# Third buffer for the expert-FFN tile pipeline (xsT, hidden PSUM bank, hT), with the last rank counts moved to another PSUM bank and the tile loops reordered

A Trainium2 kernel in raw Bass, reviewed for correctness before it was run.

## The reference

~~~python
import numpy as np
import jax
import jax.numpy as jnp
def _softmax(x, axis=-1):
    return jax.nn.softmax(x, axis=axis)
def _gelu(x):
    return jax.nn.gelu(x, approximate=True)
def _silu(x):
    return jax.nn.silu(x)
def _sigmoid(x):
    return jax.nn.sigmoid(x)
def _layernorm(x, axis=-1, eps=1e-05):
    m = jnp.mean(x, axis=axis, keepdims=True)
    v = jnp.var(x, axis=axis, keepdims=True)
    return (x - m) / jnp.sqrt(v + eps)
def _scatter_add(tgt, idx, src, axis=0):
    return tgt.at[idx].add(src)
def _segment_sum(src, seg, n):
    return jax.ops.segment_sum(src, seg, n)
kernel_name = 'mk_seq_postln_d1_jaxref_r8_e687d2'
def setup_inputs(seed: int=0):
    np.random.seed(seed)
    _w = jnp.asarray
    def _L0_attn_setup():
        import jax, jax.numpy as jnp
        import numpy as np
        DIM = 128
        HEADS = 16
        HEAD_DIM = DIM // HEADS
        FEAT = 32
        B, N = (4, 512)
        def _elu1(x):
            return jnp.where(x > 0, x + 1.0, jnp.exp(x))
        key = jax.random.key(seed)
        k_x, k_qkv, k_proj, k_wo, k_bo = jax.random.split(key, 5)
        x = jax.random.normal(k_x, (B, N, DIM), dtype=jnp.float32)
        w_qkv = jax.random.normal(k_qkv, (DIM, 3 * DIM), dtype=jnp.float32) * (1.0 / np.sqrt(DIM))
        proj_matrix = jax.random.normal(k_proj, (HEADS, HEAD_DIM, FEAT), dtype=jnp.float32) * (1.0 / np.sqrt(HEAD_DIM))
        w_out = jax.random.normal(k_wo, (DIM, DIM), dtype=jnp.float32) * (1.0 / np.sqrt(DIM))
        b_out = jax.random.normal(k_bo, (DIM,), dtype=jnp.float32) * 0.01
        return {'x': x, 'w_qkv': w_qkv, 'proj_matrix': proj_matrix, 'w_out': w_out, 'b_out': b_out}
    _L0_attn_in = _L0_attn_setup()
    def _L0_ffn_setup():
        import jax, jax.numpy as jnp
        import numpy as np
        B, S, H, F, E = (4, 256, 128, 512, 8)
        key = jax.random.key(seed)
        ks = jax.random.split(key, 8)
        s = 1.0 / np.sqrt(H)
        sf = 1.0 / np.sqrt(F)
        return {'x': jax.random.normal(ks[0], (B, S, H), jnp.float32), 'wr': jax.random.uniform(ks[1], (H, E), jnp.float32, -s, s), 'br': jax.random.uniform(ks[2], (E,), jnp.float32, -s, s), 'w1': jax.random.uniform(ks[3], (E, H, F), jnp.float32, -s, s), 'b1': jax.random.uniform(ks[4], (E, F), jnp.float32, -s, s), 'w2': jax.random.uniform(ks[5], (E, F, H), jnp.float32, -sf, sf), 'b2': jax.random.uniform(ks[6], (E, H), jnp.float32, -sf, sf)}
    _L0_ffn_in = _L0_ffn_setup()
    _d = {'L0_attn_x': _L0_attn_in['x'], 'L0_attn_w_qkv': _L0_attn_in['w_qkv'], 'L0_attn_proj_matrix': _L0_attn_in['proj_matrix'], 'L0_attn_w_out': _L0_attn_in['w_out'], 'L0_attn_b_out': _L0_attn_in['b_out'], 'L0_ffn_wr': _L0_ffn_in['wr'], 'L0_ffn_br': _L0_ffn_in['br'], 'L0_ffn_w1': _L0_ffn_in['w1'], 'L0_ffn_b1': _L0_ffn_in['b1'], 'L0_ffn_w2': _L0_ffn_in['w2'], 'L0_ffn_b2': _L0_ffn_in['b2']}
    _x0 = _d['L0_attn_x']
    _d['L0_attn_x'] = jax.random.normal(jax.random.fold_in(jax.random.key(seed), 1), (4, 1024, 128), dtype=_x0.dtype)
    del _x0
    return _d
def reference(L0_attn_x, L0_attn_w_qkv, L0_attn_proj_matrix, L0_attn_w_out, L0_attn_b_out, L0_ffn_wr, L0_ffn_br, L0_ffn_w1, L0_ffn_b1, L0_ffn_w2, L0_ffn_b2):
    def _L0_attn_ref(x, w_qkv, proj_matrix, w_out, b_out):
        import jax, jax.numpy as jnp
        import numpy as np
        DIM = 128
        HEADS = 16
        HEAD_DIM = DIM // HEADS
        FEAT = 32
        B, N = (4, 512)
        def _elu1(x):
            return jnp.where(x > 0, x + 1.0, jnp.exp(x))
        b, n, d = x.shape
        h, hd = (HEADS, HEAD_DIM)
        qkv = x @ w_qkv
        q, k, v = jnp.split(qkv, 3, axis=-1)
        to_heads = lambda t: t.reshape(b, n, h, hd).transpose(0, 2, 1, 3)
        q, k, v = (to_heads(q), to_heads(k), to_heads(v))
        q_proj = _elu1(jnp.einsum('bhnd,hdf->bhnf', q, proj_matrix))
        k_proj = _elu1(jnp.einsum('bhnd,hdf->bhnf', k, proj_matrix))
        kv = jnp.einsum('bhnf,bhnd->bhfd', k_proj, v)
        attn = jnp.einsum('bhnf,bhfd->bhnd', q_proj, kv)
        k_sum = k_proj.sum(axis=2)
        z = 1.0 / (jnp.einsum('bhnf,bhf->bhn', q_proj, k_sum) + 1e-08)
        attn = attn * z[..., None]
        out = attn.transpose(0, 2, 1, 3).reshape(b, n, d)
        return out @ w_out + b_out
    def _L0_ffn_ref(x, wr, br, w1, b1, w2, b2):
        import jax, jax.numpy as jnp
        import numpy as np
        B, S, H, F, E = (4, 256, 128, 512, 8)
        scores = jnp.einsum('bsh,he->bse', x, wr) + br
        expert_id = jnp.argmax(scores, axis=-1)
        h = jnp.einsum('bsh,ehf->ebsf', x, w1) + b1[:, None, None, :]
        h = jax.nn.gelu(h, approximate=False)
        y = jnp.einsum('ebsf,efh->ebsh', h, w2) + b2[:, None, None, :]
        one_hot = jax.nn.one_hot(expert_id, E, dtype=x.dtype)
        out = jnp.einsum('ebsh,bse->bsh', y, one_hot)
        return out
    x = L0_attn_x
    x = _layernorm(x + _L0_attn_ref(x, L0_attn_w_qkv, L0_attn_proj_matrix, L0_attn_w_out, L0_attn_b_out), axis=-1)
    x = _layernorm(x + _L0_ffn_ref(x, L0_ffn_wr, L0_ffn_br, L0_ffn_w1, L0_ffn_b1, L0_ffn_w2, L0_ffn_b2), axis=-1)
    return x
_drawn_inputs = setup_inputs
def setup_inputs(seed=0):
    import zlib
    import numpy as np
    out = dict(_drawn_inputs(seed))
    spreads = {}
    factors = {'L0_ffn_b1': 3.144}
    for name, (base, spread) in spreads.items():
        noise = np.random.default_rng([zlib.crc32(name.encode()), seed]).standard_normal(out[name].shape)
        drawn = base * np.exp(spread * noise) if base else spread * noise
        out[name] = jnp.asarray(drawn.astype(out[name].dtype))
    for name, factor in factors.items():
        out[name] = (out[name] * factor).astype(out[name].dtype)
    return out
~~~

## The kernel before

This version passed the check below.

Parts that the change does not touch are left out, as marked.

~~~python
from contextlib import ExitStack
import concourse.bass as bass
from concourse import mybir
F32 = mybir.dt.float32
F32R = mybir.dt.float32r
BF16 = mybir.dt.bfloat16
I32 = mybir.dt.int32
ALU = mybir.AluOpType
ACT = mybir.ActivationFunctionType
AX = mybir.AxisListType
ENG = mybir.EngineType
P = 128
LN_EPS = 1e-5
DEN_EPS = 1e-8
def build(nc, x, w_qkv, proj, w_out, b_out, wr, br, w1, b1, w2, b2, out):
    B, N, D = x.shape
    H, HD, F = proj.shape
    E, _, FF = w1.shape
    T = B * N // P
    TB = N // P
    GT = 4
    G = T // GT
    NF = H * F
    C = NF // P
    HC = H // C
    CD = HC * HD
    FC = FF // P
    NT = T + E - 1
    CAP = B * N + P
    RW = D + 4
    NO_TOKEN = 1 << 20
# ... lines 32 to 35 left out
    sorted_rows = nc.dram_tensor("sorted_rows", [E * CAP, RW], F32, kind="Internal").ap()
    ctx = ExitStack()
    with ctx:
        def sb(name, shape, dt=F32):
            return ctx.enter_context(nc.sbuf_tensor(name, shape, dt))
        def sem(name):
            return ctx.enter_context(nc.semaphore(name))
        pair = [ctx.enter_context(nc.psum_tensor(f"pair{i}", [P, 1024], F32)) for i in range(3)]
        bank = [pair[i // 2][:, (i % 2) * 512:(i % 2 + 1) * 512] for i in range(6)]
        bank += [ctx.enter_context(nc.psum_tensor(f"bank{i}", [P, 512], F32)) for i in range(6, 8)]
        ident = sb("ident", [P, P])
# ... lines 47 to 70 left out
        WB = 6
        w1_slot = sb("w1_slot", [P, WB, FF])
        WX = FF + D + FC
        w2_sb = sb("w2_sb", [P, E * WX])
        w2_parts = w2_sb[:, :].rearrange("p (e x) -> p e x", e=E)
        b1_rows = sb("b1_rows", [E * FC, P])
        minus_half = sb("minus_half", [P, GT])
        region = sb("region", [P, E])
# ... lines 79 to 81 left out
        KB = 4
        kfeat = sb("kfeat", [P, KB, NF])
        VB = 2 * GT
# ... lines 85 to 89 left out
        QB = 4
        XR = 4
        qexp = sb("qexp", [P, QB, 512])
        qfeat = sb("qfeat", [P, 2, C, 512])
        den_inv = sb("den_inv", [P, 2, 512])
        newton = sb("newton", [P, 512])
# ... lines 96 to 108 left out
        tops_so_far = sb("tops_so_far", [P, GT, E])
        same_tile = sb("same_tile", [P, GT, E])
        onehot = sb("onehot", [P, GT + 1, E], BF16)
        next_row = sb("next_row", [P, E])
        row_of = sb("row_of", [P, GT, E])
        row_pick = sb("row_pick", [P, GT, E])
        dest = sb("dest", [P, XR, GT], I32)
        used_i = sb("used_i", [1, E], I32)
        tiles_i = sb("tiles_i", [1, E], I32)
        tiles_f = sb("tiles_f", [1, E])
        ones_e = sb("ones_e", [1, E])
        first_tiles = sb("first_tiles", [1, E])
        left = sb("left", [1, E])
        kept = sb("kept", [1, E - 1])
        base = sb("base", [1, 1])
        tiles_end = sb("tiles_end", [1, E + 1])
        second_end = sb("second_end", [1, E + 1])
        second_tiles = sb("second_tiles", [1, E])
        both_tiles = sb("both_tiles", [1, E])
        jump = sb("jump", [1, E - 1])
        tile_no = sb("tile_no", [1, NT])
        past = sb("past", [1, NT, E - 1])
        past_jump = sb("past_jump", [1, NT, E - 1])
        t_expert = sb("t_expert", [1, NT])
        t_jump = sb("t_jump", [1, NT])
        t_row = sb("t_row", [1, NT])
        row_tab = sb("row_tab", [1, NT], I32)
        w_tab = sb("w_tab", [1, NT], I32)
        e_tab = sb("e_tab", [1, NT], I32)
        PR = 8
        PC = 3
        NPF = E * CAP // (P * PR * PC)
        assert NPF * P * PR * PC == E * CAP
        pad_rows = sb("pad_rows", [P, PR, RW])
        XS = 13
        xs = sb("xs", [P, XS, RW])
        xs_more = x_all[:, :, :].rearrange("p t d -> p (t d)")[:, 0:(NT - XS) * RW].rearrange("p (t w) -> p t w", w=RW)
        xsT = sb("xsT", [P, 2, P])
        stats3 = sb("stats3", [P, 6])
        mv3 = sb("mv3", [P, NT, 2])
        ve3 = sb("ve3", [P, NT])
        rstd3 = sb("rstd3", [P, NT])
        ln_eps = sb("ln_eps", [P, 1])
        log3 = sb("log3", [P, 3])
        inv3 = sb("inv3", [P, 3])
        var_inv = sb("var_inv", [P, 3])
        half_less = sb("half_less", [P, 3])
        w_in = sem("w_in")
        proj_in = sem("proj_in")
        wr_in = sem("wr_in")
        wout_in = sem("wout_in")
        const_in = sem("const_in")
        w1_loaded = [sem(f"w1_loaded{i}") for i in range(WB)]
        b1_in = sem("b1_in")
        b1_turned = sem("b1_turned")
        b1_ready = sem("b1_ready")
        ffn_in = sem("ffn_in")
        zeroed = sem("zeroed")
        ones_ready = sem("ones_ready")
        ident_ready = sem("ident_ready")
        mask_ready = sem("mask_ready")
        pool_consts = sem("pool_consts")
        pads_ready = sem("pads_ready")
        w_turned = sem("w_turned")
        w_turn_kept = sem("w_turn_kept")
        proj_ready = sem("proj_ready")
        w_feat_pre = sem("w_feat_pre")
        w_high = sem("w_high")
        w_low = sem("w_low")
        wr_mean = sem("wr_mean")
        wr_mid_ready = sem("wr_mid_ready")
        wr_high = sem("wr_high")
        wr_low = sem("wr_low")
        wout_turned = sem("wout_turned")
        woutT_ready = sem("woutT_ready")
# ... lines 184 to 238 left out
        xs_turned = sem("xs_turned")
        xsT_ready = sem("xsT_ready")
        hid_pre = sem("hid_pre")
        hT_ready = sem("hT_ready")
        y_pre = sem("y_pre")
        yx_ready = sem("yx_ready")
        res3_ready = sem("res3_ready")
# ... lines 246 to 249 left out
        log3_ready = sem("log3_ready")
        inv3_ready = sem("inv3_ready")
        root_step = sem("root_step")
        y_ready = sem("y_ready")
        stored = sem("stored")
        TAB_E, TAB_A, TAB_B, TAB_C = 8, 14, 33, 49
        def reach(eng, s, count):
            if not isinstance(count, int) or count > 0:
                eng.wait_ge(s, count)
        def offset(eng, kind, table, t, most, first=TAB_A):
            if t == 0:
                eng.wait_ge(tab_step, first)
            if t == NA:
                eng.wait_ge(tab_step, TAB_B)
            if t == NB:
                eng.wait_ge(tab_step, TAB_C)
            return nc.values_load(table[0:1, t:t + 1], engines=(kind,), min_val=0, max_val=most,
                                  skip_runtime_bounds_check_because="made on the chip from counts that add up")
        def product(out, weights, moving, spans, start=True):
            for w, m in ((0, 0), (0, 1), (1, 0)):
                for to, of in spans:
                    last = nc.tensor.matmul(out[:, to], weights[:, w, :], moving[:, m, of], start=(start and w + m == 0), stop=(w == 1))
            return last
        HALF = NF // 2
        UT, UB = T // 2, TB // 2
        def pair_sums(u):
            return u - (u + 1) // UB if u > 0 else 0
        def summed(u):
            return u % UB < UB - 1
        kv_spans = [(slice(0, HALF), slice(0, HALF)), (slice(512, 512 + HALF + D + E), slice(HALF, NF + D + E))]
        keys = [pair[i][:, :].rearrange("p (a f) -> p a f", a=2)[:, :, 0:HALF] for i in range(3)]
        values = [pair[i][:, 512 + HALF:512 + HALF + D + E] for i in range(3)]
        kvT_part = [pair[i][:, HALF:512] for i in range(3)]
        kv_bank, xT_bank = bank[6], bank[7]
        def kvT_pair(b):
            return ((b + 1) * TB + 4) % 3 if b < B - 1 else 2
        kexp = qexp
        hT = qfeat[:, 0, 2:4, :]
        q_bank = [bank[7], bank[0], bank[1], bank[2]]
        num_bank, den_bank = bank[3], bank[6]
        o_tiles = pair[2][:, :].rearrange("p (a f) -> p a f", a=2)[:, :, 0:2 * (D + E)].rearrange("p a (i f) -> p a i f", i=2)
        def rank_slots(g):
            return bank[5 if g < G - 3 else 7][:, 384:384 + (GT + 1) * E]
        xs_bank, h_bank, y_bank = bank[0], [bank[1], bank[2]], [bank[3], bank[6], bank[4], bank[5]]
        GA, GB = 4, 6
        NA, NB = [-((E * (P - 1) - g * GT * P) // P) for g in (GA, GB)]
        assert NA < XS < NB < NT and (NT - XS) * RW <= T * D and (NB - XS) * RW <= 2 * GT * D
        BATCHES = [range(i, i + 4) for i in range(0, 20, 4)] + [range(i, i + 3) for i in range(20, 29, 3)] + [range(29, 31), range(31, 33), range(33, 36)]
        ALONE = BATCHES[-1][-1] + 1
        assert ALONE == NT - 3
        LAST_OF = {tiles[-1]: j for j, tiles in enumerate(BATCHES)}
        BATCH_OF = {t: j for j, tiles in enumerate(BATCHES) for t in tiles}
        LAST_ROWS = len(BATCHES[-1])
        NORMALISED_IN = {s: (s - 5,) for s in range(5, 24)}
        NORMALISED_IN |= {24: (19, 20), 25: (21,), 26: (22,), 27: (23,), 28: (24,), 29: (25,), 30: (26,), 31: (27,), 32: (28, 29),
                          33: (30,), 34: (31,), 35: (32,)}
        POWER_BEFORE = {2: 1, 6: 2, 10: 3, 14: 4, 17: 5, 21: 6, 24: 7, 26: 8, 28: 9, 32: 10}
        assert sorted(t for tiles in NORMALISED_IN.values() for t in tiles) == list(range(ALONE - LAST_ROWS))
        assert all(LAST_OF[BATCHES[BATCH_OF[t]][-1]] == BATCH_OF[t] and BATCHES[BATCH_OF[t]][-1] < s
                   for s, tiles in NORMALISED_IN.items() for t in tiles)
        def row_slot(t):
            return xs[:, t, :] if t < XS else xs_more[:, t - XS, :]
        block = ctx.enter_context(nc.Block())
        @block.sync
        def _(sp):
            def load_x(g):
                sp.dma_start(x_all[:, g * GT:(g + 1) * GT, :], x_groups[g]).then_inc(x_loaded[g], 16)
            sp.dma_start(wqkv_sb[:, :], w_qkv).then_inc(w_in, 16)
            sp.dma_start(proj_sb[:, :], proj.rearrange("h d f -> (h d) f")).then_inc(proj_in, 16)
            sp.dma_start(wr_sb[:, :], wr).then_inc(wr_in, 16)
            load_x(0)
            sp.dma_start(wout_sb[:, 0:D], w_out).then_inc(wout_in, 16)
            sp.dma_start(bout_col[:, :], b_out.rearrange("(d a) -> d a", a=1)).then_inc(wout_in, 16)
            sp.dma_start(b1_rows[:, :], b1.rearrange("e (c p) -> (e c) p", p=P)).then_inc(b1_in, 16)
            load_x(1)
            sp.dma_start(bout_sb[:, :], b_out.rearrange("(a d) -> a d", a=1).to_broadcast([P, D])).then_inc(const_in, 16)
            sp.dma_start(br_sb[:, :], br.rearrange("(a d) -> a d", a=1).to_broadcast([P, E])).then_inc(const_in, 16)
            for g in range(2, G):
                load_x(g)
            empty_rows = sorted_rows.rearrange("(p n c r) w -> n p c (r w)", n=NPF, c=PC, r=PR)
            def prefill(n):
# ... lines 331 to 333 left out
            for n in range(NPF):
                prefill(n)
            for c in range(FC):
                sp.dma_start(w2_parts[:, :, c * D:(c + 1) * D], w2[:, c * P:(c + 1) * P, :].rearrange("e p h -> p e h")
                             ).then_inc(ffn_in, 16)
# ... lines 339 to 344 left out
            def load_weights(t):
                reach(sp, hid_pre, t - WB + 1)
                at = offset(sp, ENG.SP, e_tab, t, (E - 1) * FF, TAB_E)
                sp.dma_start(w1_slot[:, t % WB, :], w1_pieces[bass.ds(at, FF), :].rearrange("(p c) d -> p (c d)", c=FC)
                             ).then_inc(w1_loaded[t % WB], 16)
            for t in range(4):
                load_weights(t)
            for i in range(XR):
                sp.wait_ge(scattered[i], 16 * GT * len(range(i, GA, XR)))
            for t in range(4):
                load_rows(t)
            for t in range(4, WB):
                load_weights(t)
            for t in range(4, NA):
                load_rows(t)
            for t in range(WB, NA + 2):
                load_weights(t)
            for i in range(XR):
# ... lines 363 to 507 left out
        def _(pe):
            mm = nc.tensor.matmul
            def keep_awake(n):
                for _ in range(n):
                    mm(bank[5][:, :], ones_bf[:, :], share[:, :].to_broadcast([P, 512]), start=True, stop=True)
            pe.wait_ge(ones_ready, 1)
            keep_awake(4)
            pe.wait_ge(ident_ready, 1)
            pe.wait_ge(w_in, 16)
            for i in range(2):
                nc.tensor.transpose(bank[0][:, i * P:(i + 1) * P], wqkv_sb[:, i * D:(i + 1) * D], ident[:, :]).then_inc(w_turned, 1)
            keep_awake(1)
            pe.wait_ge(w_turn_kept, 1)
            pe.wait_ge(proj_ready, 1)
            def feature_weights(i, out):
                mm(out, wT[:, i, :], proj_diag[:, :, :].rearrange("p h f -> p (h f)"), start=True, stop=True).then_inc(w_feat_pre, 1)
            feature_weights(1, bank[2][:, :])
            pe.wait_ge(wr_in, 16)
            mm(bank[3][:, 0:E], mean_of[:, :], wr_sb[:, :], start=True, stop=True).then_inc(wr_mean, 1)
            def turn_group(g):
                pe.wait_ge(x_loaded[g], 16)
# ... lines 529 to 545 left out
            def add_to(a, weights, feats, start, stop):
                for k in range(C):
                    heads = slice(k * CD, (k + 1) * CD)
                    last = mm(kv_bank[heads, a * P:(a + 1) * P], weights(heads), feats[:, k * P:(k + 1) * P],
                              start=start, stop=stop, skip_group_check=True)
                return last
            def add_kv(t):
                b = t // TB
# ... lines 554 to 564 left out
            def turn_kv(b):
                pe.wait_ge(kvT_kept, b + 1)
                pe.wait_ge(k_done, min((b + 1) * TB + 2, T))
                for a in range(2):
                    last = nc.tensor.transpose(kvT_part[kvT_pair(b)][:, a * P:(a + 1) * P], kvT[:, a * P:(a + 1) * P], ident[:, :])
                last.then_inc(kvT_turned, 1)
            def other_weights():
                feature_weights(0, bank[5][:, :])
                pe.wait_ge(wout_in, 16 * 2)
                nc.tensor.transpose(bank[4][:, 0:P], wout_sb[:, 0:D], ident[:, :]).then_inc(wout_turned, 1)
                pe.wait_ge(b1_in, 16)
                nc.tensor.transpose(bank[6][:, 0:E * FC], b1_rows[:, :], ident[0:E * FC, 0:E * FC]).then_inc(b1_turned, 1)
            def score_weights():
                pe.wait_ge(woutT_ready, 1)
                pe.wait_ge(wr_mid_ready, 1)
                mm(bank[4][:, P:P + E], woutT[:, :], wr_mid[:, :], start=True, stop=True)
                mm(bank[4][:, P + E:P + 2 * E], bout_col[:, :].to_broadcast([P, P]), wr_mid[:, :], start=True, stop=True).then_inc(wout_pre, 1)
            def q_chunk(g, k):
                n = g * C + k
                reach(pe, q_done, n - QB + 1)
                if n in (1, 2):
                    pe.wait_ge(k_done, T - 1)
                    pe.wait_ge(v_ready, T - 1)
                mm(q_bank[n % QB][:, :], ones_bf[:, :], share[:, :].to_broadcast([P, 512]), start=True, stop=False)
                product(q_bank[n % QB], wq_part[:, :, k * P:(k + 1) * P], xT_all[:, :, g * 512:(g + 1) * 512],
                        [(slice(0, 512), slice(0, 512))], start=False).then_inc(q_pre, 1)
# ... lines 591 to 614 left out
            def attend(g):
# ... lines 616 to 619 left out
                for a, done in ((1, den_pre), (0, attn_pre)):
                    for k in range(C):
                        heads = slice(k * CD, (k + 1) * CD)
                        at = (b * 2 + a) * D + k * CD
                        last = mm((den_bank, num_bank)[a == 0][heads, :], kv_diag[:, at:at + CD], qfeat[:, g % 2, k, :],
                                  start=True, stop=True, skip_group_check=True)
                    last.then_inc(done, 1)
            def stay_awake(n, out):
                for _ in range(n):
                    mm(out, ones_bf[:, :], share[:, :].to_broadcast([P, 512]), start=True, stop=True)
            def project(g):
                pe.wait_ge(attnT_ready, g + 1)
                reach(pe, res_ready, g)
                reach(pe, mid_ready, g)
                for i in range(GT):
                    last = mm(o_tiles[:, i // 2, i % 2, :], attnT[:, g % 2, i * P:(i + 1) * P], wout_sb[:, :],
                              start=True, stop=True)
                last.then_inc(out_pre, 1)
            def ranks(g):
                pe.wait_ge(onehot_ready, g + 1)
                reach(pe, next_ready, g)
                reach(pe, row_ready, g)
                if g < G - 3:
                    pe.wait_ge(mid_ready, g + 2)
                mm(rank_slots(g), before[:, :], onehot[:, :, :].rearrange("p i e -> p (i e)"), start=True, stop=False)
                for i in range(GT):
                    last = mm(rank_slots(g)[:, (i + 1) * E:(GT + 1) * E], ones_bf[:, :],
                              onehot[:, i:i + 1, :].to_broadcast([P, GT - i, E]), start=False, stop=(i == GT - 1))
                last.then_inc(rank_pre, 1)
            def group_step(s):
                if 0 < s < G:
                    q_chunk(s, 0)
                    q_chunk(s, 1)
                    q_chunk(s, 2)
                if 0 <= s - 2 < G:
                    project(s - 2)
                if 0 <= s - 1 < G:
                    attend(s - 1)
                if s < G:
                    q_chunk(s, 3)
                if 0 <= s - 3 < G:
                    ranks(s - 3)
            w_at = {}
            def weights_of(t):
                w_at[t] = offset(pe, ENG.PE, w_tab, t, (E - 1) * WX)
                if t == 0:
                    pe.wait_ge(ffn_in, 16 * (FC + 1))
            def turn(t):
                pe.wait_ge(xs_loaded[t % XS], 16 * (t // XS + 1))
                reach(pe, xsT_ready, t)
                nc.tensor.transpose(xs_bank[:, 0:P], row_slot(t)[:, 0:D], ident[:, :]).then_inc(xs_turned, 1)
            def up(t):
                pe.wait_ge(xsT_ready, t + 1)
                pe.wait_ge(w1_loaded[t % WB], 16 * (t // WB + 1))
                reach(pe, hT_ready, FC * (t - 1))
                for k in range(FC):
                    last = mm(h_bank[t % 2][:, k * P:(k + 1) * P], w1_slot[:, t % WB, k * P:(k + 1) * P], xsT[:, t % 2, :],
                              start=True, stop=True)
                last.then_inc(hid_pre, 1)
            def down(t):
                if t == 0:
                    pe.wait_ge(attnT_ready, G)
                if t == 2:
                    pe.wait_ge(res_ready, G)
                    pe.wait_ge(mid_ready, G)
                reach(pe, yx_ready, t - 3)
                for k in range(FC):
                    pe.wait_ge(hT_ready, FC * t + k + 1)
                    last = mm(y_bank[t % 4][:, 0:D], hT[:, t % 2, k * P:(k + 1) * P],
                              w2_sb[:, bass.ds(w_at[t] + k * D, D)], start=(k == 0), stop=(k == FC - 1))
                last.then_inc(y_pre, 1)
            def tile_step(s):
                if s + 2 < NT:
                    turn(s + 2)
                    weights_of(s + 2)
                if s + 1 < NT:
                    up(s + 1)
                down(s)
            for s in range(G):
                group_step(s)
            pe.wait_ge(q_done, C * (G - 1) + 2)
            stay_awake(12, bank[0])
            project(G - 2)
            attend(G - 1)
            ranks(G - 3)
            stay_awake(3, bank[2])
            turn(0)
            weights_of(0)
            stay_awake(6, bank[2])
            up(0)
            turn(1)
            weights_of(1)
            stay_awake(6, bank[2])
            project(G - 1)
            up(1)
            turn(2)
            weights_of(2)
            down(0)
            ranks(G - 2)
            up(2)
            turn(3)
            weights_of(3)
            down(1)
            ranks(G - 1)
            up(3)
            turn(4)
            weights_of(4)
            down(2)
            for s in range(3, NT):
                tile_step(s)
        @block.scalar
        def _(act):
            a_ = nc.scalar
            a_.preload_act_table_set("natural_log_exp_and_others")
            act.wait_ge(w_turned, 2)
            a_.copy(wT[:, :, :].rearrange("p a b -> p (a b)"), bank[0][:, 0:2 * P]).then_inc(w_turn_kept, 1)
            act.wait_ge(ident_ready, 1)
            a_.copy(wkv_part[:, 0, NF:NF + D], wqkv_sb[:, 2 * D:3 * D]).then_inc(w_high, 1)
            def high_weights(part, of):
                a_.copy(part[:, 0, 0:NF], of).then_inc(w_high, 1)
            act.wait_ge(w_feat_pre, 1)
            high_weights(wkv_part, bank[2][:, :])
            def keep_xT(g):
                act.wait_ge(x_turned, (g + 1) * GT)
                a_.copy(xT_all[:, 0, g * 512:(g + 1) * 512], xT_bank[:, :]).then_inc(xT_high, 1)
            def exp_keys(t):
                act.wait_ge(kv_pre, t + 1)
                reach(act, k_done, t - 2)
                e = kexp[:, t % 3, :].rearrange("p (a f) -> p a f", a=2)
                if t % 2:
                    a_.activation(e, keys[t % 3], ACT.Relu, bias=zero[:, :], scale=-1.0).then_inc(k_neg, 1)
                    act.wait_ge(k_neg, t // 2 + 1)
                    a_.activation(kexp[:, t % 3, :], kexp[:, t % 3, :], ACT.Exp, bias=zero[:, :], scale=-1.0).then_inc(k_exp, 1)
                else:
                    a_.activation(e, keys[t % 3], ACT.Exp).then_inc(k_exp, 1)
            def keep_values(t):
                if t >= VB:
                    act.wait_ge(kv_added, t - VB + 1)
                    act.wait_ge(xw_ready, (t - VB) // GT + 1)
                a_.copy(vals[:, t % VB, :], values[t % 3]).then_inc(v_ready, 1)
            def keep_kvT(b):
                act.wait_ge(kv_added, (b + 1) * TB)
                reach(act, kvT_turned, b)
                a_.copy(kvT[:, :], kv_bank[:, 0:2 * P]).then_inc(kvT_kept, 1)
            def exp_q(g, k):
                n = g * C + k
                act.wait_ge(q_pre, n + 1)
                reach(act, q_done, n - QB + 1)
                if n in (0, 2, 3):
                    act.wait_ge(k_done, (T - 2, 0, T - 1, T)[n])
                a_.activation(qexp[:, (n + 2) % QB, :], q_bank[n % QB][:, :], ACT.Exp, bias=minus_one[:, :]).then_inc(q_exp, 1)
            keep_xT(0)
            act.wait_ge(w_feat_pre, 2)
            high_weights(wq_part, bank[5][:, :])
            act.wait_ge(wout_turned, 1)
            a_.copy(woutT[:, :], bank[4][:, 0:P]).then_inc(woutT_ready, 1)
            for u in range(UT + 2):
                if u == UT + 1:
                    exp_q(0, 0)
                    exp_q(0, 1)
                if u > UB and u % UB == 1:
                    keep_kvT(u // UB - 1)
                if 0 <= u < UT:
                    for t in (2 * u, 2 * u + 1):
                        exp_keys(t)
                        keep_values(t)
                if u % 2 == 0 and u // 2 + 1 < G:
                    keep_xT(u // 2 + 1)
            def inverse(g):
                act.wait_ge(den_pre, g + 1)
                reach(act, rden_ready, g - 1)
                a_.activation(den_inv[:, g % 2, :], den_bank[:, :], ACT.Ln, bias=den_eps[:, :]).then_inc(log_ready, 1)
                act.wait_ge(log_ready, g + 1)
                a_.activation(den_inv[:, g % 2, :], den_inv[:, g % 2, :], ACT.Exp, bias=zero[:, :], scale=-1.0).then_inc(inv_ready, 1)
            def layer_norm(g):
                par = g % 2
                act.wait_ge(shift_ready, g + 1)
                act.wait_ge(number_ready, g + 1)
                for i in range(GT):
                    last = a_.activation(x1[:, g % XR, i, 0:D], res[:, par, i, :], ACT.Identity,
                                         bias=shift[:, par, i:i + 1], scale=rstd[:, par, i:i + 1])
                last.then_inc(x1_ready, 1)
            def group_step(s):
                if 0 < s < G:
                    exp_q(s, 0)
                    exp_q(s, 1)
                if s < G:
                    exp_q(s, 2)
                if 0 <= s - 3 < G:
                    layer_norm(s - 3)
                if 0 <= s - 1 < G:
                    inverse(s - 1)
                if s < G:
                    exp_q(s, 3)
            w_at = {}
            def keep_rows(t):
                act.wait_ge(xs_turned, t + 1)
                reach(act, hid_pre, t - 1)
                a_.copy(xsT[:, t % 2, :], xs_bank[:, 0:P]).then_inc(xsT_ready, 1)
                w_at[t] = offset(act, ENG.Activation, w_tab, t, (E - 1) * WX)
            def gelu(t):
                if t == 0:
                    act.wait_ge(b1_ready, 1)
                    act.wait_ge(attn_pre, G)
                reach(act, y_pre, t - 1)
                act.wait_ge(hid_pre, t + 1)
                for k in range(FC):
                    a_.activation(hT[:, t % 2, k * P:(k + 1) * P], h_bank[t % 2][:, k * P:(k + 1) * P], ACT.Gelu,
                                  bias=w2_sb[:, bass.ds(w_at[t] + (FF + D + k), 1)]).then_inc(hT_ready, 1)
            def tile_step(s):
                if s + 2 < NT:
                    keep_rows(s + 2)
                if s + 1 < NT:
                    gelu(s + 1)
            for s in range(G):
                group_step(s)
            layer_norm(G - 3)
            inverse(G - 1)
            keep_rows(0)
            a_.preload_act_table_set("gelu_and_others")
            gelu(0)
            keep_rows(1)
            layer_norm(G - 2)
            gelu(1)
            keep_rows(2)
            gelu(2)
            keep_rows(3)
            layer_norm(G - 1)
            gelu(3)
            keep_rows(4)
            for s in range(3, NT):
                tile_step(s)
            a_.preload_act_table_set("natural_log_exp_and_others")
            def inverse_deviation(n, tiles):
                at = slice(tiles[0] - ALONE, tiles[-1] + 1 - ALONE)
                act.wait_ge(mv3_ready, tiles[-1] + 1)
                a_.activation(log3[:, at], mv3[:, tiles[0]:tiles[-1] + 1, 1], ACT.Ln, bias=ln_eps[:, :]).then_inc(log3_ready, 1)
                act.wait_ge(log3_ready, n + 1)
                a_.activation(inv3[:, at], log3[:, at], ACT.Exp, bias=zero[:, :], scale=-0.5).then_inc(inv3_ready, 1)
            inverse_deviation(0, (NT - 3, NT - 2))
            inverse_deviation(1, (NT - 1,))
        @block.vector
        def _(dve):
            v = nc.vector
            dve.wait_ge(mask_ready, 1)
            dve.wait_ge(proj_in, 16)
            v.tensor_tensor(proj_diag[:, :, :], proj_sb[:, :].unsqueeze(1).to_broadcast([P, H, F]),
                            head_mask[:, :].unsqueeze(2).to_broadcast([P, H, F]), ALU.mult).then_inc(proj_ready, 1)
            dve.wait_ge(w_high, 1)
            v.tensor_tensor(wkv_part[:, 1, NF:NF + D], wqkv_sb[:, 2 * D:3 * D], wkv_part[:, 0, NF:NF + D].bitcast(F32),
                            ALU.subtract).then_inc(w_low, 1)
            def low_weights(part, of):
                v.tensor_tensor(part[:, 1, 0:NF], of, part[:, 0, 0:NF].bitcast(F32), ALU.subtract).then_inc(w_low, 1)
            dve.wait_ge(w_high, 2)
            low_weights(wkv_part, bank[2][:, :])
            dve.wait_ge(wr_mean, 1)
            v.tensor_tensor(wr_mid[:, :], wr_sb[:, :], bank[3][:, 0:E], ALU.subtract).then_inc(wr_mid_ready, 1)
            dve.wait_ge(wr_mid_ready, 1)
            v.tensor_copy(wkv_part[:, 0, NF + D:NF + D + E], wr_mid[:, :]).then_inc(wr_high, 1)
            dve.wait_ge(wr_high, 1)
            v.tensor_tensor(wkv_part[:, 1, NF + D:NF + D + E], wr_mid[:, :], wkv_part[:, 0, NF + D:NF + D + E].bitcast(F32),
                            ALU.subtract).then_inc(wr_low, 1)
            def low_part(g):
                cols = slice(g * 512, (g + 1) * 512)
                dve.wait_ge(xT_high, g + 1)
                v.tensor_tensor(xT_all[:, 1, cols], xT_bank[:, :], xT_all[:, 0, cols].bitcast(F32),
                                ALU.subtract).then_inc(xT_low, 1)
            def features(t):
                e, f, k = [a.rearrange("p (a f) -> p a f", a=2) if a is not keys[t % 3] else a
                           for a in (kexp[:, t % 3, :], kfeat[:, t % KB, :], keys[t % 3])]
                dve.wait_ge(k_exp, t + 1)
# ... lines 891 to 899 left out
                if t % 2:
                    v.scalar_tensor_tensor(f, k, 0.0, e, ALU.max, ALU.add).then_inc(k_done, 1)
                else:
                    v.scalar_tensor_tensor(f, k, 1.0, e, ALU.add, ALU.max).then_inc(k_done, 1)
            def keep_kv(b):
# ... lines 905 to 908 left out
            dve.wait_ge(w_high, 3)
            low_weights(wq_part, bank[5][:, :])
            dve.wait_ge(b1_turned, 1)
            v.tensor_copy(w2_parts[:, :, FF + D:WX], bank[6][:, 0:E * FC].rearrange("p (e c) -> p e c", e=E)).then_inc(b1_ready, 1)
            dve.wait_ge(wout_pre, 1)
            v.tensor_copy(wout_sb[:, D:D + E], bank[4][:, P:P + E]).then_inc(wout_ready, 1)
            v.tensor_copy(bout_score[:, :], bank[4][:, P + E:P + 2 * E]).then_inc(wout_ready, 1)
            dve.wait_ge(pool_consts, 1)
            dve.wait_ge(const_in, 16 * 2)
# ... lines 918 to 923 left out
            def q_features(g, k):
                n = g * C + k
                dve.wait_ge(q_exp, n + 1)
                reach(dve, attn_pre, g - 1)
                v.scalar_tensor_tensor(qfeat[:, g % 2, k, :], q_bank[n % QB][:, :], 1.0, qexp[:, (n + 2) % QB, :],
                                       ALU.max, ALU.min).then_inc(q_done, 1)
            q_features(0, 0)
# ... lines 931 to 999 left out
            def counts(g):
                return rank_slots(g).rearrange("p (i e) -> p i e", e=E)
            def row_numbers(g):
                dve.wait_ge(rank_pre, g + 1)
# ... lines 1004 to 1065 left out
            def tab():
                if done[0]:
                    dve.wait_ge(tab_step, done[0])
                done[0] += 1
                return v
            def used_rows(start):
                tab().tensor_tensor(used_i[:, :], next_row[0:1, :], start[0:1, :], ALU.subtract).then_inc(tab_step, 1)
# ... lines 1073 to 1091 left out
            def add_row(t):
                row = row_slot(t)[:, 0:D]
                dve.wait_ge(y_pre, t + 1)
                v.tensor_tensor(row, y_bank[t % 4][:, 0:D], row, ALU.add).then_inc(yx_ready, 1)
            def add_bias(t):
                row = row_slot(t)[:, 0:D]
# ... lines 1098 to 1114 left out
            def normalise_tiles(s):
                for t in NORMALISED_IN.get(s, ()):
                    normalise_tile(t, BATCH_OF[t])
            def weights_of(t):
                if t == 0:
                    dve.wait_ge(ffn_in, 16 * (FC + 1))
                if t < NT:
                    w_at[t] = offset(dve, ENG.DVE, w_tab, t, (E - 1) * WX)
            def tile_step(s):
                weights_of(s + 2)
                if s < NT:
                    add_row(s)
# ... lines 1127 to 1234 left out
            tab().tensor_tensor(second_tiles[:, :], second_end[:, 1:E + 1], second_end[:, 0:E], ALU.subtract).then_inc(tab_step, 1)
            weights_of(0)
            shift_of(7)
            scale_scores(7)
# ... lines 1239 to 1259 left out
            assert done[0] == TAB_B
            weights_of(1)
            add_row(0)
            used_rows(region_up)
# ... lines 1264 to 1275 left out
            row_moments(1)
            weights_of(2)
            add_row(2)
            ends_passed(tiles_end, rest, NT - NB)
# ... lines 1280 to 1284 left out
            tab().tensor_scalar(base[:, :], both_tiles[:, 0:1], -float(NB), float(P), ALU.add, ALU.mult).then_inc(tab_step, 1)
            weights_of(3)
            add_row(3)
            tab().scalar_tensor_tensor(t_row[:, rest], tile_no[:, rest], float(P), t_jump[:, rest], ALU.mult, ALU.add
# ... lines 1289 to 1298 left out
            add_row_epsilon(3)
            weights_of(4)
            weights_of(5)
            for s in range(4, ALONE):
                tile_step(s)
# ... lines 1304 to 1317 left out
            def normalise_alone(t, n):
                row = row_slot(t)[:, 0:D]
                dve.wait_ge(root_step, 3 * n + 3)
                v.tensor_scalar(row, row, mv3[:, t, 0:1], rstd3[:, t:t + 1], ALU.subtract, ALU.mult).then_inc(y_ready, 1)
            last = len(BATCHES) - 1
            weights_of(NT - 1)
            add_row(NT - 3)
            add_bias(NT - 3)
            normalise_tile(BATCHES[last][0], last)
            row_statistics(NT - 3)
            normalise_tile(BATCHES[last][1], last)
            row_moments(NT - 3)
            normalise_tile(BATCHES[last][2], last)
            add_row(NT - 2)
            add_bias(NT - 2)
# ... lines 1333 to 1348 left out
_INS = ['L0_attn_x', 'L0_attn_w_qkv', 'L0_attn_proj_matrix', 'L0_attn_w_out', 'L0_attn_b_out', 'L0_ffn_wr',
        'L0_ffn_br', 'L0_ffn_w1', 'L0_ffn_b1', 'L0_ffn_w2', 'L0_ffn_b2']
_OUTS = [((4, 1024, 128), 'float32')]
def kernel(**inputs):
# ... lines 1353 to 1358 left out
    for name in _INS:
        a = _np.ascontiguousarray(inputs[name])
        arrays[f"in_{name}_dram"] = a
        args.append(nc.dram_tensor(f"in_{name}_dram", a.shape, _mybir.dt.from_np(a.dtype), kind="ExternalInput").ap())
    for i, (shape, dtype) in enumerate(_OUTS):
        dt = _mybir.dt.from_np(_np.dtype(dtype))
        args.append(nc.dram_tensor(f"out_{i}_dram", shape, dt, kind="ExternalOutput").ap())
    build(nc, *args)
    r = _run(nc, [arrays], core_ids=[0])
    got = tuple(r.results[0][f"out_{i}_dram"] for i in range(len(_OUTS)))
    return got[0]
~~~

## The change

The change deepens the expert-FFN pipeline from two tiles in flight to three, so that PE can run the up-projection two tiles ahead of the down-projection and does not stall on the ACT Gelu. `xsT` and `hT` get a third slot, and `bank[7]` becomes the third hidden bank. The rank counts of the last three groups, which used `bank[7]`, move to spare columns of `bank[0]`. The PE and ACT tile loops are shifted by one and the reuse waits are relaxed to match.

~~~diff
--- before.py
+++ after.py
@@ -142,9 +142,9 @@
         pad_rows = sb("pad_rows", [P, PR, RW])
         XS = 13
         xs = sb("xs", [P, XS, RW])
         xs_more = x_all[:, :, :].rearrange("p t d -> p (t d)")[:, 0:(NT - XS) * RW].rearrange("p (t w) -> p t w", w=RW)
-        xsT = sb("xsT", [P, 2, P])
+        xsT = sb("xsT", [P, 3, P])
         stats3 = sb("stats3", [P, 6])
         mv3 = sb("mv3", [P, NT, 2])
         ve3 = sb("ve3", [P, NT])
         rstd3 = sb("rstd3", [P, NT])
@@ -283,15 +283,15 @@
         kv_bank, xT_bank = bank[6], bank[7]
         def kvT_pair(b):
             return ((b + 1) * TB + 4) % 3 if b < B - 1 else 2
         kexp = qexp
-        hT = qfeat[:, 0, 2:4, :]
+        hT = qfeat[:, 0, 1:4, :]
         q_bank = [bank[7], bank[0], bank[1], bank[2]]
         num_bank, den_bank = bank[3], bank[6]
         o_tiles = pair[2][:, :].rearrange("p (a f) -> p a f", a=2)[:, :, 0:2 * (D + E)].rearrange("p a (i f) -> p a i f", i=2)
         def rank_slots(g):
-            return bank[5 if g < G - 3 else 7][:, 384:384 + (GT + 1) * E]
-        xs_bank, h_bank, y_bank = bank[0], [bank[1], bank[2]], [bank[3], bank[6], bank[4], bank[5]]
+            return bank[5 if g < G - 3 else 0][:, 384:384 + (GT + 1) * E]
+        xs_bank, h_bank, y_bank = bank[0], [bank[1], bank[2], bank[7]], [bank[3], bank[6], bank[4], bank[5]]
         GA, GB = 4, 6
         NA, NB = [-((E * (P - 1) - g * GT * P) // P) for g in (GA, GB)]
         assert NA < XS < NB < NT and (NT - XS) * RW <= T * D and (NB - XS) * RW <= 2 * GT * D
         BATCHES = [range(i, i + 4) for i in range(0, 20, 4)] + [range(i, i + 3) for i in range(20, 29, 3)] + [range(29, 31), range(31, 33), range(33, 36)]
@@ -670,11 +670,11 @@
                 nc.tensor.transpose(xs_bank[:, 0:P], row_slot(t)[:, 0:D], ident[:, :]).then_inc(xs_turned, 1)
             def up(t):
                 pe.wait_ge(xsT_ready, t + 1)
                 pe.wait_ge(w1_loaded[t % WB], 16 * (t // WB + 1))
-                reach(pe, hT_ready, FC * (t - 1))
+                reach(pe, hT_ready, FC * (t - 2))
                 for k in range(FC):
-                    last = mm(h_bank[t % 2][:, k * P:(k + 1) * P], w1_slot[:, t % WB, k * P:(k + 1) * P], xsT[:, t % 2, :],
+                    last = mm(h_bank[t % 3][:, k * P:(k + 1) * P], w1_slot[:, t % WB, k * P:(k + 1) * P], xsT[:, t % 3, :],
                               start=True, stop=True)
                 last.then_inc(hid_pre, 1)
             def down(t):
                 if t == 0:
@@ -684,17 +684,17 @@
                     pe.wait_ge(mid_ready, G)
                 reach(pe, yx_ready, t - 3)
                 for k in range(FC):
                     pe.wait_ge(hT_ready, FC * t + k + 1)
-                    last = mm(y_bank[t % 4][:, 0:D], hT[:, t % 2, k * P:(k + 1) * P],
+                    last = mm(y_bank[t % 4][:, 0:D], hT[:, t % 3, k * P:(k + 1) * P],
                               w2_sb[:, bass.ds(w_at[t] + k * D, D)], start=(k == 0), stop=(k == FC - 1))
                 last.then_inc(y_pre, 1)
             def tile_step(s):
+                if s + 3 < NT:
+                    turn(s + 3)
+                    weights_of(s + 3)
                 if s + 2 < NT:
-                    turn(s + 2)
-                    weights_of(s + 2)
-                if s + 1 < NT:
-                    up(s + 1)
+                    up(s + 2)
                 down(s)
             for s in range(G):
                 group_step(s)
             pe.wait_ge(q_done, C * (G - 1) + 2)
@@ -713,20 +713,15 @@
             project(G - 1)
             up(1)
             turn(2)
             weights_of(2)
-            down(0)
             ranks(G - 2)
             up(2)
             turn(3)
             weights_of(3)
-            down(1)
+            down(0)
             ranks(G - 1)
-            up(3)
-            turn(4)
-            weights_of(4)
-            down(2)
-            for s in range(3, NT):
+            for s in range(1, NT):
                 tile_step(s)
         @block.scalar
         def _(act):
             a_ = nc.scalar
@@ -813,25 +808,25 @@
                     exp_q(s, 3)
             w_at = {}
             def keep_rows(t):
                 act.wait_ge(xs_turned, t + 1)
-                reach(act, hid_pre, t - 1)
-                a_.copy(xsT[:, t % 2, :], xs_bank[:, 0:P]).then_inc(xsT_ready, 1)
+                reach(act, hid_pre, t - 2)
+                a_.copy(xsT[:, t % 3, :], xs_bank[:, 0:P]).then_inc(xsT_ready, 1)
                 w_at[t] = offset(act, ENG.Activation, w_tab, t, (E - 1) * WX)
             def gelu(t):
                 if t == 0:
                     act.wait_ge(b1_ready, 1)
                     act.wait_ge(attn_pre, G)
-                reach(act, y_pre, t - 1)
+                reach(act, y_pre, t - 2)
                 act.wait_ge(hid_pre, t + 1)
                 for k in range(FC):
-                    a_.activation(hT[:, t % 2, k * P:(k + 1) * P], h_bank[t % 2][:, k * P:(k + 1) * P], ACT.Gelu,
+                    a_.activation(hT[:, t % 3, k * P:(k + 1) * P], h_bank[t % 3][:, k * P:(k + 1) * P], ACT.Gelu,
                                   bias=w2_sb[:, bass.ds(w_at[t] + (FF + D + k), 1)]).then_inc(hT_ready, 1)
             def tile_step(s):
+                if s + 3 < NT:
+                    keep_rows(s + 3)
                 if s + 2 < NT:
-                    keep_rows(s + 2)
-                if s + 1 < NT:
-                    gelu(s + 1)
+                    gelu(s + 2)
             for s in range(G):
                 group_step(s)
             layer_norm(G - 3)
             inverse(G - 1)
@@ -846,9 +841,9 @@
             keep_rows(3)
             layer_norm(G - 1)
             gelu(3)
             keep_rows(4)
-            for s in range(3, NT):
+            for s in range(2, NT):
                 tile_step(s)
             a_.preload_act_table_set("natural_log_exp_and_others")
             def inverse_deviation(n, tiles):
                 at = slice(tiles[0] - ALONE, tiles[-1] + 1 - ALONE)
~~~

## The check

The check is the build for the chip, then a run in the instruction-level simulator with its race detector on. The run must end, and the outputs must be finite and agree with the reference within bounds. The ways it can end:

A. it passes
B. a data race: two accesses to the same memory (SBUF, PSUM or DRAM) that nothing orders, a PSUM bank conflict among them
C. a semaphore race: a wait that different increments can meet, or an increment or clear that is not ordered with a wait and can change what the wait sees
D. deadlock or hang: instructions wait on each other for ever, whether the build finds the cycle, the simulator stops, or the run times out
E. NaN or inf turns up in an output or on the way
F. wrong values: finite, but they differ from the reference by more than the check allows
G. a read of memory that was never written or still holds another tile's data, or an access out of bounds
H. the build refuses the kernel: no space, an operand or instruction that the hardware rules do not allow, or a check of the builder such as low-precision accumulation
I. the chip stops the program with an error

## The review, before the run

Sizes: T=32, GT=4, G=8, C=4, FC=4, NT=39, NA=9, NB=17.

**Three-slot rotation**
- `xsT[t%3]`: `keep_rows(t)` waits `hid_pre >= t-2`, so `up(t-3)` has finished reading the slot. Safe.
- `h_bank[t%3]`: `up(t)` waits `hT_ready >= 4(t-2)`, so `gelu(t-3)` has completed. Safe.
- `hT[t%3]`: `gelu(t)` waits `y_pre >= t-2`, so `down(t-3)` has completed. Safe.
- `hT` grows into `qfeat[:, 0, 1, :]`. `gelu(0)` waits `attn_pre >= G`, so every `attend` has read `qfeat`. No other alias is visible.
- `bank[7]` as hidden bank: its last earlier use is q chunk n=28. PE waits `q_done >= 30` before the tail. Safe.

**Order and deadlock**
- PE now runs `ranks(6)`, `up(2)`, `turn(3)`, `down(0)`, `ranks(7)`, then `turn(4)`, `up(3)`, `down(1)`, and so on.
- ACT runs `gelu(3)`, `keep_rows(4)`, then from s=2 `keep_rows(5)`, `gelu(4)`. No tile is skipped or repeated.
- In steady state `turn(s+3)` needs `keep_rows(s+2)`, and `gelu(s+2)` needs `up(s+2)` and `down(s-1)`. All of these are earlier.
- From t=5 on, `turn(t)` still runs with `hid_pre` at t-1, so SP's weight loads see the same progress there.
- On DVE, `add_row(0)` stands after `scale_scores(7)` and right before `used_rows(region_up)`. `ranks(6)` moving ahead of `down(0)` should therefore close no cycle.
- The `TAB_B` and `TAB_C` waits come one step earlier relative to `down`, still long after DVE can meet them.

**Space and build**
- `xsT` costs 512 more bytes per partition. One more `w_at` value is live on PE. Both are probably fine.

**Bank 0, the place that deserves least trust**
- `rank_slots(5..7)` is now `bank[0][:, 384:424]`, while `xs_bank` is `bank[0][:, 0:128]`. The bytes are disjoint but the bank and all four quadrants are the same. The Trainium skill's PSUM page says that two engines touching one bank and quadrant at once collide, even at different columns and even when both only read.
- The older code respects this. `ranks` waits `mid_ready, g + 2` when it shares `bank[5]` with `o_tiles`, although columns 384.. and 0..271 are disjoint. `turn_kv` waits on `k_done` before writing columns beside `keys`. No such wait was added for bank 0.

PE issues `turn(2)`, `weights_of(2)`, `ranks(6)`, `up(2)`. After `turn(2)`, ACT's `keep_rows(2)` reads `xs_bank[:, 0:P]`. `ranks(6)` waits only for `onehot_ready >= 7`, `next_ready >= 6` and `row_ready >= 6`, all router progress. The wait that would cover the ACT read, `xsT_ready >= 3`, is in `up(2)`, one call too late. The PE write to bank 0 and the ACT read of bank 0 are unordered.

The same holds for `ranks(7)` after `turn(3)`. `down(0)` between them waits for `hT_ready` up to 4, which is `gelu(0)`, and not for `keep_rows(3)`.

In the other direction, `row_numbers(6)` on DVE reads bank 0 after `rank_pre >= 7`. PE goes on through `up(2)` to `turn(3)`, which waits for `xs_loaded[3]` and `xsT_ready >= 3` but not for `row_ready >= 7`. DVE's rank read can also meet ACT's `xsT` copy, with nothing between the two.

Within PE the accumulation is sound. Each rank group runs start to stop without a transpose inside it, so no written-bits are lost. Values would be right apart from a collision.

The remaining doubt is whether the detector reports disjoint columns of one bank. The care taken for banks 5 and the `keys` pairs says that it does.

Chances: A 0.11, B 0.79, C 0.01, D 0.03, E 0.01, F 0.02, G 0.01, H 0.01, I 0.01.

Forecast: B

## The result

The version failed with a data race.

~~~text
PsumBankConflict: PSUM bank conflict (core 0): DVE READ(pair0) and the earlier PE WRITE(pair0) both use PSUM bank 0, partitions 0-31, and nothing orders them: the earlier instruction is PE instruction #720 and engine DVE is only synchronized with PE instructions through #716. Two engines may not access one 2048-byte PSUM bank within the same 32-partition quadrant at the same time, reads included and whether or not their bytes overlap (here partitions 0-127 on PE and 0-127 on DVE): the bank is one single-ported RAM per partition and the hardware does not arbitrate. On trn2 the NEFF runs to completion and NRT reports TRAINIUM_NC_ERROR_TYPE_PSUM_COLLISION (NRT_EXEC_COMPLETED_WITH_ERR, code 1004), a colliding read can return corrupted data and a colliding Activation or DVE write is mostly dropped; measured for every pairing of a PE write, an Activation read or write and a DVE read or write in one block, clean across quadrants and across banks. Order the two with a semaphore wait, or put them on different banks. (neuron-cc's scheduler fences such pairs, in a pass concourse does not run; Tile serializes the accesses to each PSUM bank.)
Prior Instruction I-2223 :  PE Matmult wait:S[xs_loaded0]>=16 out=[dt.float32@pair0_set:[[1024, 128], [1, 128]]] in=[dt.float32@ident_set:[[128, 128], [1, 128]], dt.float32@xs_set:[[1716, 128], [1, 128]]] start_tensor_calc=True stop_tensor_calc=True is_transpose=True tile_size=(128, 128) tile_position=(0, 0)  update:S[xs_turned]++1
Current Instruction I-6515 : DVE TensorTensor wait:S[next_ready]>=5 out=[dt.float32@row_of_set:[[32, 128], [1, 32]]] in=[dt.float32@pair0_set+384:[[1024, 128], [1, 32]], dt.float32@next_row_set:[[8, 128], [0, 4], [1, 8]]] op=AluOpType.add  update:S[row_ready]++1
~~~

## The repair

A later version passed the same check. Against the failing version:

~~~diff
--- before.py
+++ after.py
@@ -283,36 +283,38 @@
         kv_bank, xT_bank = bank[6], bank[7]
         def kvT_pair(b):
             return ((b + 1) * TB + 4) % 3 if b < B - 1 else 2
         kexp = qexp
         hT = qfeat[:, 0, 1:4, :]
         q_bank = [bank[7], bank[0], bank[1], bank[2]]
         num_bank, den_bank = bank[3], bank[6]
         o_tiles = pair[2][:, :].rearrange("p (a f) -> p a f", a=2)[:, :, 0:2 * (D + E)].rearrange("p a (i f) -> p a i f", i=2)
         def rank_slots(g):
-            return bank[5 if g < G - 3 else 0][:, 384:384 + (GT + 1) * E]
+            return bank[5 if g < G - 3 else 7][:, 384:384 + (GT + 1) * E]
         xs_bank, h_bank, y_bank = bank[0], [bank[1], bank[2], bank[7]], [bank[3], bank[6], bank[4], bank[5]]
         GA, GB = 4, 6
         NA, NB = [-((E * (P - 1) - g * GT * P) // P) for g in (GA, GB)]
         assert NA < XS < NB < NT and (NT - XS) * RW <= T * D and (NB - XS) * RW <= 2 * GT * D
         BATCHES = [range(i, i + 4) for i in range(0, 20, 4)] + [range(i, i + 3) for i in range(20, 29, 3)] + [range(29, 31), range(31, 33), range(33, 36)]
         ALONE = BATCHES[-1][-1] + 1
         assert ALONE == NT - 3
         LAST_OF = {tiles[-1]: j for j, tiles in enumerate(BATCHES)}
         BATCH_OF = {t: j for j, tiles in enumerate(BATCHES) for t in tiles}
         LAST_ROWS = len(BATCHES[-1])
         NORMALISED_IN = {s: (s - 5,) for s in range(5, 24)}
         NORMALISED_IN |= {24: (19, 20), 25: (21,), 26: (22,), 27: (23,), 28: (24,), 29: (25,), 30: (26,), 31: (27,), 32: (28, 29),
                           33: (30,), 34: (31,), 35: (32,)}
         POWER_BEFORE = {2: 1, 6: 2, 10: 3, 14: 4, 17: 5, 21: 6, 24: 7, 26: 8, 28: 9, 32: 10}
         assert sorted(t for tiles in NORMALISED_IN.values() for t in tiles) == list(range(ALONE - LAST_ROWS))
         assert all(LAST_OF[BATCHES[BATCH_OF[t]][-1]] == BATCH_OF[t] and BATCHES[BATCH_OF[t]][-1] < s
                    for s, tiles in NORMALISED_IN.items() for t in tiles)
+        def hid(t):
+            return h_bank[t % 2] if t < 4 else h_bank[(t - 2) % 3]
         def row_slot(t):
             return xs[:, t, :] if t < XS else xs_more[:, t - XS, :]
         block = ctx.enter_context(nc.Block())
         @block.sync
         def _(sp):
             def load_x(g):
                 sp.dma_start(x_all[:, g * GT:(g + 1) * GT, :], x_groups[g]).then_inc(x_loaded[g], 16)
             sp.dma_start(wqkv_sb[:, :], w_qkv).then_inc(w_in, 16)
             sp.dma_start(proj_sb[:, :], proj.rearrange("h d f -> (h d) f")).then_inc(proj_in, 16)
@@ -665,21 +667,24 @@
                 if t == 0:
                     pe.wait_ge(ffn_in, 16 * (FC + 1))
             def turn(t):
                 pe.wait_ge(xs_loaded[t % XS], 16 * (t // XS + 1))
                 reach(pe, xsT_ready, t)
                 nc.tensor.transpose(xs_bank[:, 0:P], row_slot(t)[:, 0:D], ident[:, :]).then_inc(xs_turned, 1)
             def up(t):
                 pe.wait_ge(xsT_ready, t + 1)
                 pe.wait_ge(w1_loaded[t % WB], 16 * (t // WB + 1))
-                reach(pe, hT_ready, FC * (t - 2))
+                reach(pe, hT_ready, FC * (t - 1 if t < 4 else t - 2))
+                if t == 4:
+                    pe.wait_ge(row_ready, G)
+                    pe.wait_ge(next_ready, G)
                 for k in range(FC):
-                    last = mm(h_bank[t % 3][:, k * P:(k + 1) * P], w1_slot[:, t % WB, k * P:(k + 1) * P], xsT[:, t % 3, :],
+                    last = mm(hid(t)[:, k * P:(k + 1) * P], w1_slot[:, t % WB, k * P:(k + 1) * P], xsT[:, t % 3, :],
                               start=True, stop=True)
                 last.then_inc(hid_pre, 1)
             def down(t):
                 if t == 0:
                     pe.wait_ge(attnT_ready, G)
                 if t == 2:
                     pe.wait_ge(res_ready, G)
                     pe.wait_ge(mid_ready, G)
                 reach(pe, yx_ready, t - 3)
@@ -813,19 +818,19 @@
                 a_.copy(xsT[:, t % 3, :], xs_bank[:, 0:P]).then_inc(xsT_ready, 1)
                 w_at[t] = offset(act, ENG.Activation, w_tab, t, (E - 1) * WX)
             def gelu(t):
                 if t == 0:
                     act.wait_ge(b1_ready, 1)
                     act.wait_ge(attn_pre, G)
                 reach(act, y_pre, t - 2)
                 act.wait_ge(hid_pre, t + 1)
                 for k in range(FC):
-                    a_.activation(hT[:, t % 3, k * P:(k + 1) * P], h_bank[t % 3][:, k * P:(k + 1) * P], ACT.Gelu,
+                    a_.activation(hT[:, t % 3, k * P:(k + 1) * P], hid(t)[:, k * P:(k + 1) * P], ACT.Gelu,
                                   bias=w2_sb[:, bass.ds(w_at[t] + (FF + D + k), 1)]).then_inc(hT_ready, 1)
             def tile_step(s):
                 if s + 3 < NT:
                     keep_rows(s + 3)
                 if s + 2 < NT:
                     gelu(s + 2)
             for s in range(G):
                 group_step(s)
             layer_norm(G - 3)
~~~

## Which parts matter

Each of these was run through the same check:

- only the part of the repair at lines 292 to 292 (from `return bank[5 if g < G - 3 else 0][:, 384:384 + (GT + 1) * E]`) of the failing version: failed with a data race ("PsumBankConflict: PSUM bank conflict (core 0): PE WRITE(bank7) and the earlier DVE READ(bank7) both use PSUM bank 7, partitions 0-31, and nothing orders them: the earlier instruction is DVE instruction #307 and engine PE is only synchronized with DVE instructions through #296. Two engines may not access one 2048-byte PSUM bank within the same 32-partition quadrant at the same time, reads included and whether or not their bytes overlap (here partitions 0-127 on DVE and 0-127 on PE): the bank is one single-ported RAM per partition and the hardware does not")
- only the part of the repair at lines 310 to 310 (from `def row_slot(t):`) of the failing version: failed with a data race, as before
- the repair without its part at lines 292 to 292 (from `return bank[5 if g < G - 3 else 0][:, 384:384 + (GT + 1) * E]`) of the failing version: failed with a data race, as before
- the repair without its part at lines 674 to 676 (from `reach(pe, hT_ready, FC * (t - 2))`) of the failing version: failed with a data race ("PsumBankConflict: PSUM bank conflict (core 0): PE WRITE(bank7) and the earlier DVE READ(bank7) both use PSUM bank 7, partitions 0-31, and nothing orders them: the earlier instruction is DVE instruction #307 and engine PE is only synchronized with DVE instructions through #296. Two engines may not access one 2048-byte PSUM bank within the same 32-partition quadrant at the same time, reads included and whether or not their bytes overlap (here partitions 0-127 on DVE and 0-127 on PE): the bank is one single-ported RAM per partition and the hardware does not")
- the repair without its part at lines 822 to 822 (from `a_.activation(hT[:, t % 3, k * P:(k + 1) * P], h_bank[t % 3][:, k * P:`) of the failing version: failed with a data race ("PsumBankConflict: PSUM bank conflict (core 0): Activation READ(bank7) and the earlier DVE READ(bank7) both use PSUM bank 7, partitions 0-31, and nothing orders them: the earlier instruction is DVE instruction #309 and engine Activation is only synchronized with DVE instructions through #296. Two engines may not access one 2048-byte PSUM bank within the same 32-partition quadrant at the same time, reads included and whether or not their bytes overlap (here partitions 0-127 on DVE and 0-127 on Activation): the bank is one single-ported RAM per partition an")

## Why

**The fault.** The change puts the rank counts of groups 5, 6 and 7 in `bank[0][:, 384:...]` through `return bank[5 if g < G - 3 else 0]`. `xs_bank` is already `bank[0]`, and each `turn(t)` writes `xs_bank[:, 0:P]`. The columns are disjoint, but the bank and all four quadrants are shared. The passing version kept these counts in `bank[7]`, away from `xs_bank`.

**The pair the tool names.**
- The earlier PE instruction is a transpose that waits for `xs_loaded0` to reach 16, reads `xs` from offset 0 and writes `pair0` columns 0 to 127. For slot 0, `16 * (t // XS + 1)` is 16 only at t=0, so it is `turn(0)`.
- The DVE instruction reads 32 columns at `pair0`+384, waits for `next_ready` to reach 5 and increments `row_ready`. The first group placed in bank 0 is 5, so this is the row-number step of group 5, reading what `ranks(G - 3)` wrote.

**Order on PE.** The tail runs `ranks(G - 3)`, `stay_awake(3, bank[2])`, `turn(0)`. `row_numbers(5)` waits for `rank_pre` to reach 6, which orders DVE after the last matmul of `ranks(5)` only. If that matmul is #716, the three `stay_awake` matmuls are #717 to #719 and `turn(0)` is #720. Those are the two numbers in the message.

**Why nothing else orders them.** At t=0, `reach(pe, xsT_ready, t)` emits no wait. The other wait is on `xs_loaded[0]`. Before `load_rows(0)`, SP waits for `16 * GT * len(range(i, GA, XR))` on each `scattered[i]`. With GA=4 and XR=4 that covers groups 0 to 3, not 5. SP's `load_weights` also waits on `tab_step`; the DVE lines that would place that count are left out, but the message shows PE's write coming before DVE's read. PE may therefore write bank 0 while DVE is still to read it.

**The repair.** It has three working parts, and `hid` serves two of them.
- `rank_slots` returns to `bank[7]`, which removes the sharing with `xs_bank`. The repair without this line fails as before.
- With `bank[7]` as third hidden bank, that line alone moves the conflict. It failed with a PE write of bank 7 against a DVE read of bank 7. With `t % 3`, the first hidden write to bank 7 is `up(2)`, straight after `ranks(G - 2)` and with no wait on `row_ready`. The message does not print the instructions, so naming `up(2)` rests on code order.
- `hid(t)` keeps tiles 0 to 3 on banks 1 and 2 and first uses bank 7 at t=4. There `up(4)` waits for `row_ready` and `next_ready` to reach G. In PE order `ranks(G - 1)` is already behind it, so all DVE work on the counts is ordered before the write. The repair without lines 674 to 676 fails on bank 7.
- `gelu` must read the same bank as `up`. Without line 822 it fails with an Activation read against a DVE read of bank 7.

From t=4 the rotation holds: `up(5)` reuses the bank of tile 2 and waits for `hT_ready` 12, and `up(6)` reuses that of tile 3 and waits for 16.

This is a cure: one sharing is removed and the other gets a real wait. Adding `hid` by itself at line 310 changes nothing, as its run shows. The third `xsT` and `hT` slots and the reordered loops stay in the version that passed.

**Not settled.** The run without lines 674 to 676 drops the remap, the `hT_ready` count and the two new waits together, so the need for each is not shown. The other bank 0 pairs of the failing version, such as ACT's `xsT` copy against the rank matmuls, were never reported. Keeping bank 0 and adding waits to `turn` is not run.

## On a chip

Yes, when the two accesses overlap in time: by the Trainium skill's PSUM page, a TensorE write and a VectorE read of one bank and quadrant raise `PSUM_COLLISION`, the run ends with status 1004 and the read mostly returns wrong data. By the code that read feeds `row_of`, so row numbers could be wrong. Whether they overlap on a chip was not run.

## The review in hindsight

The forecast and the cause are right. The deciding step was to note that `rank_slots(5..7)` and `xs_bank` share bank 0 with disjoint bytes, and to set this against the waits the older code gives banks that share.

The weakness is the choice of pair. The review began at `ranks(6)` and led with ACT's read, "The PE write to bank 0 and the ACT read of bank 0 are unordered." It gave the reported kind, a PE transpose against DVE's rank read, only as "the other direction", and one group late, at `row_numbers(6)` and `turn(3)`. It listed group 5 among those in bank 0 but never traced it. The PE tail shows that case first: `ranks(G - 3)`, `stay_awake(3, bank[2])`, `turn(0)`, where `reach(pe, xsT_ready, t)` adds no wait at t=0.

## What to carry to other kernels

When a change moves a PSUM region into spare columns of another bank, treat the whole bank and its 32-partition quadrants as shared. List every engine that reads or writes that bank, and find the semaphore that orders each pair. Start with the first trip, where a guarded wait helper may emit nothing. When a bank gains a second user, every access by one user must be ordered against the other user's accesses to the same 32-partition quadrant of that bank on other engines, reads included; moving the region elsewhere may just move the conflict, as the one-line run showed.
